# Field-interaction recommender: embedding gathers, three interaction layers, pooled MLP scores

A Trainium2 kernel in raw Bass, and a series of changes to it. Each change is traced through the code, then its result is given.

The kernel gathers 32 embedding rows for each of 2048 samples in 16 tiles of 128, splits every value into three bf16 parts, turns the parts on PE, and runs three interaction layers over 64 blocks of 512 columns, then a small MLP. Layer 0 comes from squares of pairwise field sums. Layers 1 and 2 run as 256 units of four terms: VectorE multiplies rows in `kept` by the current layer input, and PE contracts the products into `accs`, layer 2 trailing layer 1 by `OFF` = 6 units. ScalarE applies the activations and copies at fixed steps (n, i) that PE follows through the same tables, Pool gathers, splits and folds, and SP loads rows and stores results. Counted semaphores order everything: each buffer or PSUM bank is reused after waits that cover its readers.

## The inputs

The reference program's inputs, by name, type and shape:

~~~text
dense_ctx: float32 [2048, 16]
ids: int32 [2048, 32]
tbl_0: float32 [125000, 16]
tbl_1: float32 [12500, 16]
tbl_2: float32 [1000, 16]
tbl_3: float32 [1000, 16]
tbl_4: float32 [12500, 16]
tbl_5: float32 [1250, 16]
tbl_6: float32 [125000, 16]
tbl_7: float32 [12500, 16]
tbl_8: float32 [1000, 16]
tbl_9: float32 [1250, 16]
tbl_10: float32 [1250, 16]
tbl_11: float32 [1000, 16]
tbl_12: float32 [1250, 16]
tbl_13: float32 [1250, 16]
tbl_14: float32 [1250, 16]
tbl_15: float32 [125000, 16]
tbl_16: float32 [1000, 16]
tbl_17: float32 [125000, 16]
tbl_18: float32 [1250, 16]
tbl_19: float32 [12500, 16]
tbl_20: float32 [12500, 16]
tbl_21: float32 [1000, 16]
tbl_22: float32 [1000, 16]
tbl_23: float32 [12500, 16]
tbl_24: float32 [125000, 16]
tbl_25: float32 [12500, 16]
tbl_26: float32 [1250, 16]
tbl_27: float32 [1250, 16]
tbl_28: float32 [1000, 16]
tbl_29: float32 [125000, 16]
tbl_30: float32 [1000, 16]
tbl_31: float32 [12500, 16]
W_top1: float32 [208, 512]
b_top1: float32 [512]
W_top2: float32 [512, 256]
b_top2: float32 [256]
W_top3: float32 [256, 1]
L0_rec_W0: float32 [32, 32, 64]
L0_rec_W1: float32 [32, 64, 64]
L0_rec_W2: float32 [32, 64, 64]
~~~

## The kernel

This version passes the check below.

~~~python
from contextlib import ExitStack
import concourse.bass as bass
import numpy as np
from concourse import mybir
FP32 = mybir.dt.float32
BF16 = mybir.dt.bfloat16
I32 = mybir.dt.int32
U32 = mybir.dt.uint32
ACT = mybir.ActivationFunctionType
ALU = mybir.AluOpType
AXIS = mybir.AxisListType
B, M, D, K = 2048, 32, 16, 64
NB = 128
BT = B // NB
BLK = 512
BLOCKS = B * D // BLK
PAIRS = BLOCKS // 2
H1, H2, ND = 512, 256, 16
ST = 5
GT = 4
UNITS = BLOCKS * GT
OFF = 6
LAST = UNITS + OFF
KEPT = 10
PARTS = [(1, 32, 96), (0, 0, 32), (0, 96, 128)]
BUFS = {1: 3, 2: 2}
MADE = GT
EARLY = 24
WARM = 16
TURN_AT = {1: (1, 3), 2: (3, 0), 4: (0, 0)}
SUMS_AT = {1: [(2, 1), (4, 0), (4, 3), (5, 1), (5, 3)], 2: [(3, 2), (4, 0), (4, 2), (5, 0), (5, 2)]}
L0_AT = {1: [(4, 1), (4, 3), (5, 1), (5, 3), (6, 1)], 2: [(4, 1), (4, 3), (5, 1), (5, 3), (6, 1)]}
X1_AT = {1: (6, 2), 2: (6, 2)}
for later in range(3, PAIRS):
    TURN_AT.setdefault(later, (-1, 1))
    SUMS_AT[later] = [(0, 2) if later == 4 else (0, 0), (1, 1), (2, 2), (4, 0), (4, 3)]
    L0_AT[later] = [(3, 0), (3, 2), (4, 2), (5, 0), (5, 2)]
    X1_AT[later] = (6, 0)
def places(table):
    at = {}
    for p, where in table.items():
        for t, (o, i) in enumerate(where if isinstance(where, list) else [where]):
            at[8 * (p - 1) + o, i] = (p, t)
    return at
TURNS, SUMS, L0S, X1S = (places(table) for table in (TURN_AT, SUMS_AT, L0_AT, X1_AT))
SPLIT_AT = {1: (9, 10), 2: (4, 5)}
for later in range(3, BT):
    SPLIT_AT[later] = (1, 4)
PIECES = 9
GROUPS = [(0, 4), (4, 4), (8, 4), (12, 3), (15, 1)]
LAST_GROUP = len(GROUPS) - 1
def pieces_at():
    at = {}
    for g, (first, tiles) in enumerate(GROUPS[:-1]):
        start = 16 * (first + tiles - 1) + 31
        for q in range(PIECES):
            if g < 3:
                at[start + 8 * (q // 2) + 2 * (q % 2), 2] = (g, q)
            else:
                at[start - 7 + q, 2] = (g, q)
    return at
PIECES_AT = pieces_at()
HALF = BLK // 2
def halved(layer, s):
    return (layer, s) in ((1, 0), (2, BLOCKS - 1))
def tower(nc, dense_t, ids, tables, w_top1, b_top1, w_top2, b_top2, w_top3, w0_pairs, w0_all, w1, w2,
          sel_sums, identity, x0_rows, out):
    with ExitStack() as ctx:
        def sb(name, shape, dt=FP32):
            return ctx.enter_context(nc.sbuf_tensor(name, shape, dt))
        def pb(name, shape):
            return ctx.enter_context(nc.psum_tensor(name, shape, FP32))
        def sem(name):
            return ctx.enter_context(nc.semaphore(name))
        ident_b = sb("ident_b", [128, 128], BF16)
        sums = sb("sums", [128, ST, 128], BF16)
        u = sb("u", [128, ST + 1, K])
        wk = {1: sb("w1s", [128, 16, K]), 2: sb("w2s", [128, 16, K])}
        wt_a = sb("wt_a", [128, H1])
        wt_b = sb("wt_b", [K + ND + 1, H1])
        wt2 = sb("wt2", [128, H1 // 128, H2])
        wt3 = sb("wt3", [128, H2 // 128])
        bt2 = sb("bt2", [128, H2 // 128])
        idx = sb("idx", [128, BT, M], I32)
        emb = [sb(f"emb{i}", [128, M, D]) for i in range(2)]
        parts = sb("parts", [128, D, 4, M], BF16)
        rest = sb("rest", [128, D, M])
        x0 = [sb(f"x0_{i}", [128, 2, BLK], BF16) for i in range(2)]
        sq = [sb(f"sq{i}", [128, 2, BLK]) for i in range(2)]
        prod = {l: sb(f"prod{l}", [128, BUFS[l], GT, BLK]) for l in (1, 2)}
        kept = sb("kept", [128, KEPT, GT, BLK])
        zin = sb("zin", [128, 6, BLK])
        x3f = sb("x3f", [128, 4, BLK])
        x3 = x3f[0:K, :, :]
        fields = [x3f[96:128, 2 * i:2 * i + 2, :] for i in range(2)]
        z12 = sb("z12", [128, 2, 4 * NB])
        z3d = sb("z3d", [K + ND + 1, 2, 4 * NB])
        h1 = sb("h1", [128, H1 // 128, 4 * NB])
        h2 = sb("h2", [128, H2 // 128, 4 * NB])
        y = sb("y", [128, BT])
        y_last = sb("y_last", [1, NB])
        rows = MADE * GT
        flat = prod[1][:, :, :, :].rearrange("p a b n -> p (a b n)")
        pairs_in = flat[:, 0:2 * (ST + 1) * K].rearrange("p (a t k) -> p a t k", a=2, t=ST + 1)
        at = 2 * (ST + 1) * K
        all_in = flat[0:M, at:at + 2 * M * K].rearrange("p (m k) -> p m k", k=K)
        at += 2 * M * K
        wsum = flat[0:M, at:at + K]
        at += K
        ident = flat[:, at:at + 128]
        flat = prod[2][:, :, :, :].rearrange("p a b n -> p (a b n)")
        sums_raw = flat[:, 0:ST * 128].rearrange("p (t c) -> p t c", c=128)
        twice = flat[:, ST * 128:ST * 128 + (ST + 1) * K].rearrange("p (t k) -> p t k", k=K)
        pick = flat[:, 1024:1024 + rows * 64].bitcast(BF16).rearrange("p (b c) -> p b c", c=128)
        xp1 = pb("xp1", [128, BLK])
        accs = pb("accs", [128, 2, BLK])
        acc0 = pb("acc0", [128, BLK])
        wide = pb("wide", [128, 2, BLK])
        xe = pb("xe", [128, 2, BLK])
        xp = {1: xp1[:, :], 2: xe[:, 0, :]}
        exch = xe[:, 1, :]
        s_ids0 = sem("ids_first_loaded")
        s_ids = sem("ids_loaded")
        s_const = sem("consts_loaded")
        s_w0 = sem("w0_loaded")
        s_w12 = sem("w12_loaded")
        s_wtop = sem("wtop_loaded")
        s_early = sem("early_fields_gathered")
        s_gather = [sem(f"gathered{i}") for i in range(2)]
        s_sel = sem("selectors_ready")
        s_dense = [sem(f"dense_loaded{i}") for i in range(2)]
        s_wadd = sem("w0_added")
        s_u = sem("u_ready")
        s_pick = sem("row_selectors_ready")
        s_zero = sem("fourth_place_zero")
        s_high0 = sem("first_high_ready")
        s_rest0 = sem("first_rest_ready")
        s_mid0 = sem("first_middle_ready")
        s_low0 = sem("first_low_ready")
        s_turn0 = sem("first_turned")
        s_x0a = sem("first_block_turned_copied")
        s_x0b = sem("second_block_turned_copied")
        s_sum0 = sem("first_sums_ready")
        s_sq0 = sem("first_squares_ready")
        s_made = sem("row_made")
        s_madea = sem("row_kept_by_act")
        s_madeb = sem("row_kept_by_dve")
        s_high = sem("high_ready")
        s_rest = sem("rest_ready")
        s_mid = sem("middle_ready")
        s_low = sem("low_ready")
        s_wide = sem("wide_ready")
        s_took = sem("wide_taken")
        s_fields0 = sem("first_fields_copied")
        s_l0 = sem("l0_tile_done")
        s_fields = sem("fields_copied")
        s_stored = [sem(f"fields_stored{i}") for i in range(2)]
        s_kept = [sem(f"rows_kept{i}") for i in range(KEPT)]
        s_prod = {1: sem("prod1_ready"), 2: sem("prod2_ready")}
        s_done = {1: sem("unit1_done"), 2: sem("unit2_done")}
        s_x = {1: sem("x1_ready"), 2: sem("x2_ready")}
        s_xz = {1: sem("x1_taken"), 2: sem("x2_taken"), 3: sem("x3_taken")}
        s_zp = sem("z12_pair_added")
        s_zt = sem("z12_folding")
        s_z12 = sem("z12_ready")
        s_z3p = sem("z3_pair_added")
        s_z3t = sem("z3_folding")
        s_z3 = sem("z3_ready")
        s_z3l = sem("z3_last_folding")
        s_ev = sem("event_ready")
        s_taken = sem("event_taken")
        s_out = sem("out_stored")
        sum_banks = [wide, xe, accs, xe, accs]
        row_banks = [wide[:, 0, :], wide[:, 1, :], xe[:, 0, :], xe[:, 1, :], accs[:, 1, :]]
        by_dve = (1, 3)
        early, late = slice(0, EARLY), slice(EARLY, M)
        first_splits = [(slice(0, D), early), (slice(0, D // 2), late), (slice(D // 2, D), late)]
        def act_rows(b):
            return b - sum(r < b for r in by_dve)
        block = ctx.enter_context(nc.Block())
        @block.sync
        def _(sp):
            sp.dma_start(idx[:, 0, :], ids[0:NB, :]).then_inc(s_ids0, 16)
            sp.dma_start(ident, identity).then_inc(s_const, 16)
            sp.dma_start(sums_raw, sel_sums).then_inc(s_const, 16)
            sp.dma_start(idx[:, 1:BT, :], ids[NB:B, :].rearrange("(t p) f -> p t f", p=NB)).then_inc(s_ids, 16)
            for l, w in ((1, w1), (2, w2)):
                for lo, r in ((0, 0), (32, 1), (64, 1), (96, 0)):
                    sp.dma_start(wk[l][lo:lo + 32, :, :],
                                 w.rearrange("(r t) h k -> r h t k", r=2)[r, lo % 64:lo % 64 + 32])\
                        .then_inc(s_w12, 16)
            sp.dma_start(wt_a[:, :], w_top1[0:2 * K, :]).then_inc(s_wtop, 16)
            sp.dma_start(wt_b[0:K + ND, :], w_top1[2 * K:3 * K + ND, :]).then_inc(s_wtop, 16)
            sp.dma_start(wt_b[K + ND:K + ND + 1, :], b_top1.rearrange("(a n) -> a n", a=1)).then_inc(s_wtop, 16)
            sp.dma_start(wt2[:, :, :], w_top2.rearrange("(k p) n -> p k n", p=128)).then_inc(s_wtop, 16)
            sp.dma_start(wt3[:, :], w_top3.rearrange("(k p) n -> p (k n)", p=128),
                         allow_slow_non_contiguous=True).then_inc(s_wtop, 16)
            sp.dma_start(bt2[:, :], b_top2.rearrange("(k p) -> p k", p=128),
                         allow_slow_non_contiguous=True).then_inc(s_wtop, 16)
            def keep_rows(n):
                s, g = n // 4, n % 4
                if n >= KEPT:
                    sp.wait_ge(s_prod[2], n - KEPT + 1)
                for r, lo, hi in PARTS:
                    row = 16 * r + GT * g
                    sp.dma_start(
                        kept[lo:hi, n % KEPT, :, :].rearrange("p a n -> p (a n)"),
                        x0_rows[s // 2, s % 2:s % 2 + 1, row:row + GT, :].rearrange("j m n -> j (m n)")
                        .to_broadcast([hi - lo, GT * BLK])).then_inc(s_kept[n % KEPT], 16)
            def store_y(g):
                first, tiles = GROUPS[g]
                if g < LAST_GROUP:
                    sp.wait_ge(s_taken, 7 * g + 7)
                    sp.dma_start(out.rearrange("(t p) one -> p (t one)", p=NB)[:, first:first + tiles],
                                 y[:, first:first + tiles], allow_slow_non_contiguous=True).then_inc(s_out, 16)
                else:
                    sp.wait_ge(s_taken, 7 * g + 4)
                    sp.dma_start(out.rearrange("b one -> one b")[:, first * NB:B], y_last[:, :]).then_inc(s_out, 16)
            sp.wait_ge(s_fields0, 1)
            sp.dma_start(x0_rows[0].rearrange("j m n -> m j n"), fields[0]).then_inc(s_stored[0], 16)
            for n in range(MADE, UNITS):
                if n % 8 == 0 or n == MADE:
                    p = n // 8
                    sp.wait_ge(s_stored[p % 2], 16 * (p // 2 + 1))
                keep_rows(n)
            for g in range(len(GROUPS)):
                store_y(g)
            sp.wait_ge(s_out, 16 * len(GROUPS))
        @block.gpsimd
        def _(pool):
            def gather(t, lo, hi):
                if lo == 0 and t == 2:
                    pool.wait_ge(s_high0, len(first_splits))
                    pool.wait_ge(s_rest0, len(first_splits))
                elif lo == 0 and t > 2:
                    pool.wait_ge(s_high, t - 2)
                    pool.wait_ge(s_rest, t - 2)
                for m in range(lo, hi):
                    pool.indirect_dma_start(
                        emb[t % 2][:, m, :], None, tables[m],
                        bass.IndirectOffsetOnAxis(ap=idx[:, t, m:m + 1].bitcast(U32), axis=0)
                    ).then_inc(s_early if t == 0 and m < EARLY else s_gather[t % 2], 16)
            def split_rest(t):
                pool.wait_ge(s_high, t)
                pool.tensor_tensor(rest[:, :, :], emb[t % 2][:, :, :].rearrange("p m d -> p d m"),
                                   parts[:, :, 0, :], ALU.subtract).then_inc(s_rest, 1)
            def split_low(t):
                pool.wait_ge(s_mid, t)
                pool.tensor_tensor(parts[:, :, 2, :], rest[:, :, :], parts[:, :, 1, :],
                                   ALU.subtract).then_inc(s_low, 1)
            def z12_pair(pair):
                a = 2 * (pair % 3)
                pool.wait_ge(s_xz[1], 2 * pair + 2)
                pool.wait_ge(s_xz[2], 2 * pair + 2)
                pool.tensor_tensor(zin[:, a, :], zin[:, a, :], zin[:, a + 1, :], ALU.add).then_inc(s_zp, 1)
            def z12_fold(t):
                a, b = 2 * (2 * t % 3), 2 * ((2 * t + 1) % 3)
                pool.wait_ge(s_zp, 2 * t + 2)
                pool.tensor_tensor(zin[:, a, :], zin[:, a, :], zin[:, b, :], ALU.add).then_inc(s_zt, 1)
                pool.wait_ge(s_zt, 2 * t + 1)
                pool.tensor_tensor(zin[:, a, 0:2 * NB], zin[:, a, 0:2 * NB], zin[:, a, 2 * NB:4 * NB],
                                   ALU.add).then_inc(s_zt, 1)
                pool.wait_ge(s_zt, 2 * t + 2)
                g = [i for i, (first, tiles) in enumerate(GROUPS) if first <= t < first + tiles][0]
                c = (t - GROUPS[g][0]) * NB
                if g >= 2:
                    pool.wait_ge(s_ev, 7 * (g - 2) + 4)
                pool.tensor_tensor(z12[:, g % 2, c:c + NB], zin[:, a, 0:NB], zin[:, a, NB:2 * NB],
                                   ALU.add).then_inc(s_z12, 1)
            def z3_pair(pair):
                a = 2 * (pair % 2)
                pool.wait_ge(s_xz[3], 2 * pair + 2)
                pool.tensor_tensor(x3[:, a, :], x3[:, a, :], x3[:, a + 1, :], ALU.add).then_inc(s_z3p, 1)
            def z3_last_but_one():
                pool.wait_ge(s_z3p, PAIRS - 1)
                pool.wait_ge(s_xz[3], BLOCKS - 1)
                pool.tensor_tensor(x3[:, 0, :], x3[:, 0, :], x3[:, 2, :], ALU.add).then_inc(s_z3t, 1)
                pool.wait_ge(s_z3t, 2 * BT - 1)
                pool.tensor_tensor(x3[:, 0, 0:2 * NB], x3[:, 0, 0:2 * NB], x3[:, 0, 2 * NB:4 * NB],
                                   ALU.add).then_inc(s_z3t, 1)
                pool.wait_ge(s_z3t, 2 * BT)
                pool.tensor_tensor(x3[:, 0, 0:NB], x3[:, 0, 0:NB], x3[:, 0, NB:2 * NB], ALU.add).then_inc(s_z3t, 1)
            def z3_fold(t):
                pool.wait_ge(s_z3p, 2 * t + 2)
                pool.tensor_tensor(x3[:, 0, :], x3[:, 0, :], x3[:, 2, :], ALU.add).then_inc(s_z3t, 1)
                pool.wait_ge(s_z3t, 2 * t + 1)
                pool.tensor_tensor(x3[:, 0, 0:2 * NB], x3[:, 0, 0:2 * NB], x3[:, 0, 2 * NB:4 * NB],
                                   ALU.add).then_inc(s_z3t, 1)
                pool.wait_ge(s_z3t, 2 * t + 2)
                g = [i for i, (first, tiles) in enumerate(GROUPS) if first <= t < first + tiles][0]
                c = (t - GROUPS[g][0]) * NB
                if g >= 2:
                    pool.wait_ge(s_ev, 7 * (g - 2) + 4)
                pool.tensor_tensor(z3d[0:K, g % 2, c:c + NB], x3[:, 0, 0:NB], x3[:, 0, NB:2 * NB],
                                   ALU.add).then_inc(s_z3, 1)
            pool.wait_ge(s_ids0, 16)
            gather(0, 0, M)
            pool.wait_ge(s_ids, 16)
            for k, (ready, count) in enumerate(((s_turn0, 2), (s_x[1], 1), (s_prod[1], 4), (s_prod[1], 6))):
                pool.wait_ge(ready, count)
                gather(1, k * M // 4, (k + 1) * M // 4)
            split_rest(1)
            split_low(1)
            done = 0
            for n in range(10, LAST):
                t = n // 16 + 1
                if 2 <= t < BT and n % 16 == SPLIT_AT[t][0] + 1:
                    split_rest(t)
                if 2 <= t < BT and n % 16 == SPLIT_AT[t][1] + 1:
                    split_low(t)
                due = min(13 * (n - 9) // 4, M + 5 * (n - 19) // 2, M + 2 * (n - 5), M * (BT - 2))
                due = max(due, done)
                if due > done:
                    pool.wait_ge(s_prod[1], n)
                for k in range(done, due):
                    gather(2 + k // M, k % M, k % M + 1)
                done = due
                if n % 8 == 2:
                    z12_pair(n // 8 - 1)
                if n % 16 == 2 and n >= 18:
                    z12_fold(n // 16 - 1)
                if n % 8 == 7 and n >= 15 and n // 8 - 1 < PAIRS - 1:
                    z3_pair(n // 8 - 1)
                if n % 16 == 7 and n >= 23 and n // 16 - 1 < BT - 1:
                    z3_fold(n // 16 - 1)
            z3_last_but_one()
        @block.scalar
        def _(act):
            act.dma_start(pairs_in, w0_pairs).then_inc(s_w0, 16)
            act.dma_start(all_in, w0_all).then_inc(s_w0, 16)
            def load_dense(g):
                first, tiles = GROUPS[g]
                if g >= 2:
                    act.wait_ge(s_ev, 7 * (g - 2) + 4)
                act.dma_start(z3d[K:K + ND + 1, g % 2, 0:tiles * NB],
                              dense_t[:, first * NB:(first + tiles) * NB]).then_inc(s_dense[g % 2], 16)
            def split_first_high(k):
                d, m = first_splits[k]
                if k == 0:
                    act.wait_ge(s_early, 16 * EARLY)
                elif k == 1:
                    act.wait_ge(s_gather[0], 16 * (M - EARLY))
                nc.scalar.copy(parts[:, d, 0, m], emb[0][:, m, d].rearrange("p m d -> p d m")).then_inc(s_high0, 1)
            def split_first_mid(k):
                d, m = first_splits[k]
                act.wait_ge(s_rest0, k + 1)
                nc.scalar.copy(parts[:, d, 1, m], rest[:, d, m]).then_inc(s_mid0, 1)
            def first_square(t):
                if t >= 2:
                    act.wait_ge(s_l0, t - 1)
                act.wait_ge(s_sum0, t + 1)
                n = 2 if t < ST - 1 else 1
                nc.scalar.activation(sq[t % 2][:, 0:n, :], sum_banks[t][:, 0:n, :], ACT.Square).then_inc(s_sq0, 1)
            def keep_made(b):
                act.wait_ge(s_made, b + 1)
                nc.scalar.copy(kept[:, b // GT, b % GT, :], row_banks[b % len(row_banks)]).then_inc(s_madea, 1)
            def split_high(t):
                tile0 = M - EARLY if t % 2 == 0 else M
                act.wait_ge(s_gather[t % 2], 16 * (tile0 + M * (t // 2)))
                nc.scalar.copy(parts[:, :, 0, :], emb[t % 2][:, :, :].rearrange("p m d -> p d m"))\
                    .then_inc(s_high, 1)
            def split_mid(t):
                act.wait_ge(s_rest, t)
                nc.scalar.copy(parts[:, :, 1, :], rest[:, :, :]).then_inc(s_mid, 1)
            def take_x0(p):
                act.wait_ge(s_wide, 6 * (p - 1) + 1)
                nc.scalar.copy(x0[p % 2][:, :, :], wide[:, :, :]).then_inc(s_took, 1)
            def square(p, t):
                k = ST * p + t
                if k >= 2:
                    act.wait_ge(s_l0, k - 1)
                act.wait_ge(s_wide, 6 * (p - 1) + 2 + t)
                if t == 0:
                    if p >= 2:
                        act.wait_ge(s_stored[p % 2], 16 * (p // 2))
                    nc.scalar.copy(fields[p % 2], wide[0:M, :, :]).then_inc(s_fields, 1)
                n = 2 if t < ST - 1 else 1
                nc.scalar.activation(sq[k % 2][:, 0:n, :], wide[:, 0:n, :], ACT.Square).then_inc(s_took, 1)
                if t == 0:
                    act.wait_ge(s_fields, p)
                    act.dma_start(x0_rows[p].rearrange("j m n -> m j n"), fields[p % 2])\
                        .then_inc(s_stored[p % 2], 16)
            def take_x1(s):
                j = s % 2
                act.wait_ge(s_l0, ST * (s // 2 + 1))
                if s:
                    act.wait_ge(s_prod[1], 4 * s)
                src = acc0[64 * j:64 * j + 64, :]
                nc.scalar.activation(xp[1][0:64, :], src, ACT.Relu)
                nc.scalar.activation(xp[1][64:128, :], src, ACT.Relu).then_inc(s_x[1], 1)
                if s == 0:
                    for b in range(GT, rows):
                        keep_made(b)
                if s >= 6:
                    act.wait_ge(s_z12, (s - 6) // 4 + 1)
                nc.scalar.activation(zin[0:64, s % 6, :], src, ACT.Relu).then_inc(s_xz[1], 1)
            def take_x2(s):
                act.wait_ge(s_done[1], 4 * s + 4)
                if s:
                    act.wait_ge(s_prod[2], 4 * s)
                if halved(1, s):
                    src = [(accs[64 * c:64 * c + 64, s % 2, 0:HALF], slice(HALF * c, HALF * c + HALF))
                           for c in range(2)]
                else:
                    src = [(accs[0:64, s % 2, :], slice(0, BLK))]
                for half in range(2):
                    for bank, cols in src:
                        last = nc.scalar.activation(xp[2][64 * half:64 * half + 64, cols], bank, ACT.Relu)
                last.then_inc(s_x[2], 1)
                if s >= 6:
                    act.wait_ge(s_z12, (s - 6) // 4 + 1)
                for bank, cols in src:
                    last = nc.scalar.activation(zin[64:128, s % 6, cols], bank, ACT.Relu)
                last.then_inc(s_xz[2], 1)
            def take_x3(s):
                act.wait_ge(s_done[2], 4 * s + 4)
                if s >= 4:
                    act.wait_ge(s_z3, s // 4)
                if halved(2, s):
                    for c in range(2):
                        last = nc.scalar.activation(x3[:, s % 4, HALF * c:HALF * c + HALF],
                                                    accs[64 * c:64 * c + 64, s % 2, 0:HALF], ACT.Relu)
                else:
                    last = nc.scalar.activation(x3[:, s % 4, :], accs[64:128, s % 2, :], ACT.Relu)
                last.then_inc(s_xz[3], 1)
            def take_event(g, e):
                first, tiles = GROUPS[g]
                n = tiles * NB
                act.wait_ge(s_ev, 7 * g + e + 1)
                if e < 4:
                    nc.scalar.activation(h1[:, e, 0:n], exch[:, 0:n], ACT.Relu).then_inc(s_taken, 1)
                elif e < 6:
                    nc.scalar.activation(h2[:, e - 4, 0:n], exch[:, 0:n], ACT.Relu,
                                         bias=bt2[:, e - 4:e - 3]).then_inc(s_taken, 1)
                else:
                    nc.scalar.copy(y[:, first:first + tiles], exch[:, 0:tiles]).then_inc(s_taken, 1)
                if e == 3 and g + 2 < len(GROUPS):
                    load_dense(g + 2)
            def take_last(e):
                act.wait_ge(s_ev, 7 * LAST_GROUP + e + 1)
                if e == 0:
                    nc.scalar.activation(h1[:, :, 0:NB], exch[:, :].rearrange("p (c n) -> p c n", n=NB),
                                         ACT.Relu).then_inc(s_taken, 1)
                elif e < 3:
                    nc.scalar.activation(h2[:, e - 1, 0:NB], wide[:, e - 1, 0:NB], ACT.Relu,
                                         bias=bt2[:, e - 1:e]).then_inc(s_taken, 1)
                else:
                    nc.scalar.copy(y_last[:, :], exch[0:1, 0:NB]).then_inc(s_taken, 1)
            load_dense(0)
            load_dense(1)
            split_first_high(0)
            split_first_mid(0)
            split_first_high(1)
            split_first_high(2)
            split_first_mid(1)
            split_first_mid(2)
            act.wait_ge(s_turn0, 1)
            nc.scalar.copy(x0[0][:, 0, :], wide[:, 0, :]).then_inc(s_x0a, 1)
            for t in range(ST):
                first_square(t)
            for b in range(GT):
                if b not in by_dve:
                    keep_made(b)
            take_x1(0)
            act.wait_ge(s_wtop, 16 * 6)
            for n in range(LAST):
                for i in range(GT):
                    t = n // 16 + 1
                    if i == 1 and t < BT and n % 16 == SPLIT_AT[t][0]:
                        split_high(t)
                    if i == 1 and t < BT and n % 16 == SPLIT_AT[t][1]:
                        split_mid(t)
                    if n % 4 == (OFF - 1) % 4 and i == 0 and 0 <= n - OFF + 1 < UNITS:
                        take_x2((n - OFF + 1) // 4)
                    if n % 4 == (OFF + 4) % 4 and i == 0 and n >= OFF + 4:
                        take_x3((n - OFF - 4) // 4)
                    if (n, i) in TURNS:
                        take_x0(TURNS[n, i][0])
                    if (n, i) in SUMS:
                        square(*SUMS[n, i])
                    if n % 8 == 2 and i == 0 and n + 2 < UNITS:
                        take_x1((n + 2) // 4)
                    if (n, i) in X1S:
                        take_x1(2 * X1S[n, i][0])
                    if (n, i) in PIECES_AT:
                        g, q = PIECES_AT[n, i]
                        if q < 4 or q == 8:
                            take_event(g, min(q, 6))
                        elif q % 2:
                            take_event(g, 4 + (q - 4) // 2)
            take_x3(BLOCKS - 1)
            for e in range(4):
                take_last(e)
        @block.vector
        def _(dve):
            dve.wait_ge(s_const, 16 * 2)
            nc.vector.tensor_copy(sums[:, :, :], sums_raw).then_inc(s_sel, 1)
            nc.vector.tensor_copy(ident_b[:, :], ident).then_inc(s_sel, 1)
            dve.wait_ge(s_sel, 1)
            for c in range(2):
                field = sums[:, ST - 1, M + 16 * c:M + 16 * c + 2 * rows].rearrange("p (a b) -> p b a", a=2)
                nc.vector.tensor_copy(pick[:, :, 64 * c:64 * c + 64].rearrange("p b (a q) -> p b a q", a=2),
                                      field.unsqueeze(3).to_broadcast([128, rows, 2, 32])).then_inc(s_pick, 1)
            nc.vector.memset(parts[:, :, 3, :], 0.0).then_inc(s_zero, 1)
            dve.wait_ge(s_w0, 16 * 2)
            nc.vector.tensor_tensor(twice, pairs_in[:, 0, :, :], pairs_in[:, 1, :, :], ALU.add)\
                .then_inc(s_wadd, 1)
            nc.vector.tensor_reduce(wsum, all_in.rearrange("p m k -> p k m"), AXIS.X, ALU.add).then_inc(s_wadd, 1)
            dve.wait_ge(s_wadd, 2)
            nc.vector.tensor_scalar(u[:, :, :], twice, 0.5, None, ALU.mult).then_inc(s_wadd, 1)
            dve.wait_ge(s_wadd, 3)
            nc.vector.scalar_tensor_tensor(u[0:M, 0, :], wsum, -0.5, twice[0:M, 0, :], ALU.mult, ALU.add)\
                .then_inc(s_u, 1)
            def split_first_rest(k):
                d, m = first_splits[k]
                dve.wait_ge(s_high0, k + 1)
                nc.vector.tensor_tensor(rest[:, d, m], emb[0][:, m, d].rearrange("p m d -> p d m"),
                                        parts[:, d, 0, m], ALU.subtract).then_inc(s_rest0, 1)
            def split_first_low(k):
                d, m = first_splits[k]
                dve.wait_ge(s_mid0, k + 1)
                nc.vector.tensor_tensor(parts[:, d, 2, m], rest[:, d, m], parts[:, d, 1, m],
                                        ALU.subtract).then_inc(s_low0, 1)
            def keep_made(b):
                dve.wait_ge(s_made, b + 1)
                nc.vector.tensor_copy(kept[:, b // GT, b % GT, :], row_banks[b % len(row_banks)])\
                    .then_inc(s_madeb, 1)
            def z3_last():
                dve.wait_ge(s_xz[3], BLOCKS)
                nc.vector.tensor_tensor(x3[:, 3, 0:2 * NB], x3[:, 3, 0:2 * NB], x3[:, 3, 2 * NB:4 * NB],
                                        ALU.add).then_inc(s_z3l, 1)
                dve.wait_ge(s_z3l, 1)
                nc.vector.tensor_tensor(x3[:, 3, 0:NB], x3[:, 3, 0:NB], x3[:, 3, NB:2 * NB],
                                        ALU.add).then_inc(s_z3l, 1)
                dve.wait_ge(s_z3l, 2)
                dve.wait_ge(s_z3t, 2 * BT + 1)
                g = LAST_GROUP
                dve.wait_ge(s_ev, 7 * (g - 2) + 4)
                dve.wait_ge(s_z3, BT - 1)
                nc.vector.tensor_tensor(z3d[0:K, g % 2, 0:NB], x3[:, 3, 0:NB], x3[:, 0, 0:NB],
                                        ALU.add).then_inc(s_z3, 1)
            def products(layer, q):
                if q % 4 == 0:
                    dve.wait_ge(s_x[layer], q // 4 + 1)
                if layer == 1:
                    if q < MADE:
                        dve.wait_ge(s_madea, act_rows(GT * (q + 1)))
                        dve.wait_ge(s_madeb, len(by_dve))
                    else:
                        loads = q // KEPT + (q % KEPT >= MADE)
                        dve.wait_ge(s_kept[q % KEPT], 48 * loads)
                if q >= BUFS[layer]:
                    dve.wait_ge(s_done[layer], q - BUFS[layer] + 1)
                nc.vector.tensor_tensor(prod[layer][:, q % BUFS[layer], :, :], kept[:, q % KEPT, :, :],
                                        xp[layer][:, :].unsqueeze(1).to_broadcast([128, GT, BLK]),
                                        ALU.mult).then_inc(s_prod[layer], 1)
            split_first_rest(0)
            split_first_low(0)
            split_first_rest(1)
            split_first_rest(2)
            split_first_low(1)
            split_first_low(2)
            dve.wait_ge(s_turn0, 2)
            nc.vector.tensor_copy(x0[0][:, 1, :], wide[:, 1, :]).then_inc(s_x0b, 1)
            dve.wait_ge(s_sq0, 1)
            nc.vector.tensor_copy(fields[0], wide[0:M, :, :]).then_inc(s_fields0, 1)
            for b in by_dve:
                keep_made(b)
            for n in range(LAST):
                if n < UNITS:
                    products(1, n)
                if n >= OFF:
                    products(2, n - OFF)
            z3_last()
        @block.tensor
        def _(pe):
            mm = nc.tensor.matmul
            def turn_block(p, j):
                for i in range(4):
                    d = 8 * (p % 2) + 2 * i + j
                    last = mm(wide[:, j, i * NB:(i + 1) * NB], parts[:, d, :, :].rearrange("p a m -> p (a m)"),
                              ident_b[:, :], start=True, stop=True)
                return last
            def turn(p):
                if p == 1:
                    pe.wait_ge(s_low0, 3)
                    pe.wait_ge(s_madea, act_rows(rows))
                else:
                    pe.wait_ge(s_low, p // 2)
                    pe.wait_ge(s_took, 6 * (p - 1))
                turn_block(p, 0)
                turn_block(p, 1).then_inc(s_wide, 1)
            def sum_block(p, t, j, bank):
                for c in range(2):
                    last = mm(bank[64 * c:64 * c + 64, :], sums[:, t, 64 * c:64 * c + 64], x0[p % 2][:, j, :],
                              start=True, stop=True)
                return last
            def sum_last(p, bank):
                for j in range(2):
                    last = mm(bank[64 * j:64 * j + 64, :], sums[:, ST - 1, 0:64], x0[p % 2][:, j, :],
                              start=True, stop=True)
                return last
            def sum_fields(p, t):
                pe.wait_ge(s_took, 6 * (p - 1) + 1 + t)
                if t < ST - 1:
                    sum_block(p, t, 0, wide[:, 0, :])
                    last = sum_block(p, t, 1, wide[:, 1, :])
                else:
                    last = sum_last(p, wide[:, 0, :])
                last.then_inc(s_wide, 1)
            def l0_tile(p, t):
                k = ST * p + t
                if p == 0:
                    pe.wait_ge(s_sq0, t + 1)
                else:
                    pe.wait_ge(s_took, 6 * (p - 1) + 2 + t)
                if t == 0 and p:
                    pe.wait_ge(s_xz[1], 2 * p)
                for j in range(2):
                    w, squares = (u[:, t, :], sq[k % 2][:, j, :]) if t < ST - 1 else \
                        (u[:, t + j, :], sq[k % 2][:, 0, :])
                    last = mm(acc0[64 * j:64 * j + 64, :], w, squares, start=t == 0, stop=t == ST - 1)
                last.then_inc(s_l0, 1)
            def first_sums(t):
                if t == 0:
                    pe.wait_ge(s_x0a, 1)
                elif t >= 3:
                    pe.wait_ge(s_sq0, t - 1)
                if t < ST - 1:
                    sum_block(0, t, 0, sum_banks[t][:, 0, :])
                    if t == 0:
                        pe.wait_ge(s_x0b, 1)
                    last = sum_block(0, t, 1, sum_banks[t][:, 1, :])
                else:
                    last = sum_last(0, sum_banks[t][:, 0, :])
                last.then_inc(s_sum0, 1)
            def make_row(b):
                r = b - len(row_banks)
                if r >= 0 and r in by_dve:
                    pe.wait_ge(s_madeb, by_dve.index(r) + 1)
                elif r >= 0:
                    pe.wait_ge(s_madea, act_rows(r + 1))
                bank = row_banks[b % len(row_banks)]
                for c in range(2):
                    last = mm(bank[64 * c:64 * c + 64, :], pick[:, b, 64 * c:64 * c + 64], x0[0][:, 0, :],
                              start=True, stop=True)
                last.then_inc(s_made, 1)
            def contract(layer, q, i):
                t = GT * (q % 4) + i
                s = q // 4
                if i == 0:
                    pe.wait_ge(s_prod[layer], q + 1)
                if t == 0 and s >= 2:
                    pe.wait_ge(s_xz[layer + 1], s - 1)
                if t == 0 and (layer, s) in ((2, 0), (2, BLOCKS - 1)):
                    pe.wait_ge(s_xz[2], s + 1)
                if halved(layer, s):
                    for c in range(2):
                        last = mm(accs[64 * c:64 * c + 64, s % 2, 0:HALF], wk[layer][:, t, :],
                                  prod[layer][:, q % BUFS[layer], i, HALF * c:HALF * c + HALF],
                                  start=t == 0, stop=t == 15)
                else:
                    last = mm(accs[64 * (layer - 1):64 * layer, s % 2, :], wk[layer][:, t, :],
                              prod[layer][:, q % BUFS[layer], i, :], start=t == 0, stop=t == 15)
                if i == GT - 1:
                    last.then_inc(s_done[layer], 1)
            def h1_rows(g, q, at):
                n = GROUPS[g][1] * NB
                for src, w in ((z12[:, g % 2, 0:n], wt_a), (z3d[:, g % 2, 0:n], wt_b)):
                    for c in range(2):
                        col = 128 * q + 64 * c
                        last = mm(exch[64 * c:64 * c + 64, at:at + n], w[:, col:col + 64], src,
                                  start=w is wt_a, stop=w is wt_b)
                return last
            def h2_rows(g, j, bank, steps):
                n = GROUPS[g][1] * NB
                for k in steps:
                    for c in range(2):
                        col = 128 * j + 64 * c
                        last = mm(bank[64 * c:64 * c + 64, 0:n], wt2[:, k, col:col + 64], h1[:, k, 0:n],
                                  start=k == 0, stop=k == 3)
                return last
            def y_rows(g):
                for t in range(GROUPS[g][1]):
                    for k in range(2):
                        for c in range(2):
                            b = t * NB + 64 * c
                            last = mm(exch[64 * c:64 * c + 64, t:t + 1], h2[:, k, b:b + 64],
                                      wt3[:, k:k + 1], start=k == 0, stop=k == 1)
                return last
            def sums_ready(g):
                first, tiles = GROUPS[g]
                pe.wait_ge(s_dense[g % 2], 16 * (g // 2 + 1))
                pe.wait_ge(s_z12, first + tiles)
                pe.wait_ge(s_z3, first + tiles)
            def piece(g, q):
                if q < 4 or q % 2 == 0:
                    e = 7 * g + (q if q < 4 else q // 2 + 2)
                    if e:
                        pe.wait_ge(s_taken, e)
                if q == 0:
                    sums_ready(g)
                if q < 4:
                    h1_rows(g, q, 0).then_inc(s_ev, 1)
                elif q < 8:
                    last = h2_rows(g, (q - 4) // 2, exch, (0, 1) if q % 2 == 0 else (2, 3))
                    if q % 2:
                        last.then_inc(s_ev, 1)
                else:
                    y_rows(g).then_inc(s_ev, 1)
            pe.wait_ge(s_sel, 2)
            pe.wait_ge(s_pick, 2)
            pe.wait_ge(s_zero, 1)
            pe.wait_ge(s_u, 1)
            pe.wait_ge(s_early, 16 * EARLY)
            for k in range(WARM):
                if k == WARM - 2:
                    pe.wait_ge(s_low0, 2)
                    for j in range(2):
                        turn_block(0, j).then_inc(s_turn0, 1)
                mm(acc0[:, 0:(ST + 1) * K], u[:, 0:2, :].rearrange("p t k -> p (t k)"),
                   u[:, :, :].rearrange("p t k -> p (t k)"), start=True, stop=True)
            for t in range(3):
                first_sums(t)
            l0_tile(0, 0)
            first_sums(3)
            l0_tile(0, 1)
            first_sums(4)
            l0_tile(0, 2)
            pe.wait_ge(s_fields0, 1)
            pe.wait_ge(s_sq0, 4)
            for b in range(GT):
                make_row(b)
            l0_tile(0, 3)
            l0_tile(0, 4)
            for b in range(GT, 9):
                make_row(b)
            pe.wait_ge(s_w12, 16 * 8)
            pe.wait_ge(s_wtop, 16 * 6)
            for n in range(LAST):
                if n == 0:
                    for b in range(9, 12):
                        make_row(b)
                elif n == 1:
                    for b in range(12, rows):
                        make_row(b)
                for i in range(GT):
                    if n < UNITS:
                        contract(1, n, i)
                    if n >= OFF:
                        contract(2, n - OFF, i)
                    if (n, i) in TURNS:
                        turn(TURNS[n, i][0])
                    if (n, i) in SUMS:
                        sum_fields(*SUMS[n, i])
                    if (n, i) in L0S:
                        l0_tile(*L0S[n, i])
                    if (n, i) in PIECES_AT:
                        piece(*PIECES_AT[n, i])
            g = LAST_GROUP
            pe.wait_ge(s_taken, 7 * g)
            sums_ready(g)
            for q in range(4):
                last = h1_rows(g, q, q * NB)
            last.then_inc(s_ev, 1)
            pe.wait_ge(s_taken, 7 * g + 1)
            for j in range(2):
                h2_rows(g, j, wide[:, j, :], range(4)).then_inc(s_ev, 1)
            pe.wait_ge(s_taken, 7 * g + 3)
            for k in range(2):
                last = mm(exch[0:1, 0:NB], wt3[:, k:k + 1], h2[:, k, 0:NB], start=k == 0, stop=k == 1)
            last.then_inc(s_ev, 1)
def kernel(**inputs):
    import numpy as _np
    import concourse.bacc as _bacc
    from concourse import mybir as _mybir
    from concourse.bass_utils import run_bass_kernel_spmd as _run
    nc = _bacc.Bacc("TRN2", target_bir_lowering=False, num_devices=1)
    arrays = {}
    def dram(name, a):
        a = _np.ascontiguousarray(a)
        arrays[f"in_{name}"] = a
        return nc.dram_tensor(f"in_{name}", a.shape, _mybir.dt.from_np(a.dtype), kind="ExternalInput").ap()
    args = {n: dram(n, inputs[n]) for n in inputs if n not in ("dense_ctx", "L0_rec_W0")}
    p = _np.arange(128)[:, None, None]
    t = _np.arange(ST)[None, :, None]
    q = _np.arange(128)[None, None, :]
    shift = _np.where(4 * t + q // M <= M // 2, 4 * t + q // M, 0)
    sel_sums = (((p % M == q % M) | (p % M == (q % M + shift) % M)) & (p < 3 * M)).astype(_np.float32)
    w0 = _np.asarray(inputs["L0_rec_W0"])
    w0_pairs = _np.zeros((128, 2, ST + 1, K), _np.float32)
    for s in range(M // 2 + 1):
        for a in range(M):
            for row, tile in ((s % 4 * M + a, s // 4), (64 + a, ST))[:1 + (s // 4 == ST - 1)]:
                w0_pairs[row, 0, tile] = w0[a, (a + s) % M]
                if s < M // 2:
                    w0_pairs[row, 1, tile] = w0[(a + s) % M, a]
    w0_all = _np.concatenate([w0, w0.transpose(1, 0, 2)], axis=1)
    dense_t = _np.concatenate([_np.asarray(inputs["dense_ctx"]).T, _np.ones((1, B), _np.float32)])
    x0_rows = nc.dram_tensor("x0_rows", (PAIRS, 2, M, BLK), FP32, kind="Internal").ap()
    out = nc.dram_tensor("out_0", (B, 1), FP32, kind="ExternalOutput").ap()
    tower(nc, dram("dense_t", dense_t), args["ids"], [args[f"tbl_{f}"] for f in range(M)],
          args["W_top1"], args["b_top1"], args["W_top2"], args["b_top2"], args["W_top3"],
          dram("w0_pairs", w0_pairs), dram("w0_all", w0_all), args["L0_rec_W1"], args["L0_rec_W2"],
          dram("sel_sums", sel_sums),
          dram("identity", _np.eye(128, dtype=_np.float32)), x0_rows, out)
    r = _run(nc, [arrays], core_ids=[0])
    return r.results[0]["out_0"]
~~~

## The check

Each version is built for the chip and then run in the instruction-level simulator with its race detector on. The run must end, and the outputs must be finite and agree with the reference within bounds. A version can fail by a data race (a PSUM bank conflict among them), a semaphore race, a deadlock, NaN or inf, wrong values, a read of memory that it has not written, or a refusal by the build. The simulator fills memory that was never written with NaN and refuses most reads of bytes that still belong to an earlier tile.

## Change 1, to the kernel above

~~~diff
--- before.py
+++ after.py
@@ -43,24 +43,29 @@
             at[8 * (p - 1) + o, i] = (p, t)
     return at
 TURNS, SUMS, L0S, X1S = (places(table) for table in (TURN_AT, SUMS_AT, L0_AT, X1_AT))
-SPLIT_AT = {1: (9, 10), 2: (4, 5)}
+SPLIT_AT = {1: (8, 8), 2: (4, 5)}
 for later in range(3, BT):
     SPLIT_AT[later] = (1, 4)
+MID_TILE = {1: 2}
 PIECES = 9
-GROUPS = [(0, 4), (4, 4), (8, 4), (12, 3), (15, 1)]
+GROUPS = [(2 * g, 2) for g in range(7)] + [(14, 1), (15, 1)]
 LAST_GROUP = len(GROUPS) - 1
+WIDEST = 2 * NB
 def pieces_at():
     at = {}
     for g, (first, tiles) in enumerate(GROUPS[:-1]):
-        start = 16 * (first + tiles - 1) + 31
+        ready = 16 * (first + tiles - 1) + 31
         for q in range(PIECES):
-            if g < 3:
-                at[start + 8 * (q // 2) + 2 * (q % 2), 2] = (g, q)
+            if g < LAST_GROUP - 2:
+                at[ready + (4 * q if q < 8 else 30), 2] = (g, q)
+            elif g == LAST_GROUP - 2:
+                at[ready + q, 2] = (g, q)
             else:
-                at[start - 7 + q, 2] = (g, q)
+                at[ready - 5 + q, 2] = (g, q)
     return at
 PIECES_AT = pieces_at()
 HALF = BLK // 2
+X2S = {(4 * s + (OFF - 1 if s else OFF - 2), 0): s for s in range(BLOCKS)}
 def halved(layer, s):
     return (layer, s) in ((1, 0), (2, BLOCKS - 1))
 def tower(nc, dense_t, ids, tables, w_top1, b_top1, w_top2, b_top2, w_top3, w0_pairs, w0_all, w1, w2,
@@ -93,10 +98,10 @@
         x3f = sb("x3f", [128, 4, BLK])
         x3 = x3f[0:K, :, :]
         fields = [x3f[96:128, 2 * i:2 * i + 2, :] for i in range(2)]
-        z12 = sb("z12", [128, 2, 4 * NB])
-        z3d = sb("z3d", [K + ND + 1, 2, 4 * NB])
-        h1 = sb("h1", [128, H1 // 128, 4 * NB])
-        h2 = sb("h2", [128, H2 // 128, 4 * NB])
+        z12 = sb("z12", [128, 2, WIDEST])
+        z3d = sb("z3d", [K + ND + 1, 2, WIDEST])
+        h1 = sb("h1", [128, H1 // 128, WIDEST])
+        h2 = sb("h2", [128, H2 // 128, WIDEST])
         y = sb("y", [128, BT])
         y_last = sb("y_last", [1, NB])
         rows = MADE * GT
~~~

The change cuts the top layers into nine smaller groups with a new piece schedule, narrows their buffers to `WIDEST`, moves tile 1's split earlier, and defines `MID_TILE` and `X2S`. Two things are to be checked: whether `PIECES_AT` holds every piece of every group once and in order, and whether each reused half of `z12` and `z3d` has been read before it is rewritten.

Groups 0 to 5 hold two tiles and have `ready` = 47, 79, 111, 143, 175 and 207. Their keys are `ready` + 0, 4, ..., 28 and then `ready` + 30, so group 0 ends at 77 before group 1 begins at 79, and group 5 ends at 237. Group 6 takes 239 to 247. Group 7 has `ready` = 255 and takes 250 to 258, below `LAST` = 262. These are 72 distinct keys, rising with the piece number, and PE and ScalarE read the same table.

Half `g % 2` of `z12` and `z3d` is read by `h1_rows` in pieces 0 to 3, and piece 3 raises `s_ev` to 7 * g + 4. The Trainium skill's TensorE page states that matmuls complete in program order, so that count covers every read. `z12_fold`, `z3_fold`, `z3_last` and `load_dense` wait for `7 * (g - 2) + 4` before they rewrite the half. The folds that group g - 2's pieces wait for are of tiles before group g, so this wait closes no circle. `SPLIT_AT[1]` = (8, 8) runs `split_high(1)` and then `split_mid(1)` at (8, 1). Pool's last gathers of tile 1 need `s_prod[1]` at 6, from VectorE unit 5, and its `split_rest(1)` needs `s_high` at 1, which `split_high(1)` raises. Nothing reads `MID_TILE` or `X2S` yet. Two tiles fill columns 0 to 255, exactly `WIDEST`.

Verdict: it passes the check.

Result: the version passed the check.

## Change 2, on top of change 1

~~~diff
--- before.py
+++ after.py
@@ -27,9 +27,9 @@
 MADE = GT
 EARLY = 24
 WARM = 16
-TURN_AT = {1: (1, 3), 2: (3, 0), 4: (0, 0)}
-SUMS_AT = {1: [(2, 1), (4, 0), (4, 3), (5, 1), (5, 3)], 2: [(3, 2), (4, 0), (4, 2), (5, 0), (5, 2)]}
-L0_AT = {1: [(4, 1), (4, 3), (5, 1), (5, 3), (6, 1)], 2: [(4, 1), (4, 3), (5, 1), (5, 3), (6, 1)]}
+TURN_AT = {1: (1, 3), 2: (2, 0), 4: (0, 0)}
+SUMS_AT = {1: [(2, 1), (4, 0), (4, 3), (5, 1), (5, 3)], 2: [(2, 2), (3, 1), (4, 0), (4, 3), (5, 2)]}
+L0_AT = {1: [(4, 1), (4, 3), (5, 1), (5, 3), (6, 1)], 2: [(3, 3), (4, 1), (4, 3), (5, 2), (6, 0)]}
 X1_AT = {1: (6, 2), 2: (6, 2)}
 for later in range(3, PAIRS):
     TURN_AT.setdefault(later, (-1, 1))
@@ -473,10 +473,10 @@
                     t = n // 16 + 1
                     if i == 1 and t < BT and n % 16 == SPLIT_AT[t][0]:
                         split_high(t)
-                    if i == 1 and t < BT and n % 16 == SPLIT_AT[t][1]:
+                    if t < BT and n % 16 == SPLIT_AT[t][1] and i == MID_TILE.get(t, 1):
                         split_mid(t)
-                    if n % 4 == (OFF - 1) % 4 and i == 0 and 0 <= n - OFF + 1 < UNITS:
-                        take_x2((n - OFF + 1) // 4)
+                    if (n, i) in X2S:
+                        take_x2(X2S[n, i])
                     if n % 4 == (OFF + 4) % 4 and i == 0 and n >= OFF + 4:
                         take_x3((n - OFF - 4) // 4)
                     if (n, i) in TURNS:
~~~

The change moves pair 2's turn, four of its sums and its layer-0 tiles earlier, and makes ScalarE place `split_mid` by `MID_TILE` and `take_x2` by `X2S`. Two things are to be checked: whether `s_low` can reach the count that `turn(2)` awaits before ScalarE blocks in `take_x0(2)`, and whether `take_x2(0)` at its new step finds `s_done[1]` complete and `xe[:, 0, :]` free.

`turn(2)` now stands at (10, 0) and waits for `s_low` at 1 and `s_took` at 6. ScalarE runs `split_high(1)` at (8, 1) and, with `MID_TILE` = {1: 2}, `split_mid(1)` at (8, 2). Between them Pool's `split_rest(1)` needs only `s_high`, and `split_low(1)` then needs only `s_mid`. Both ScalarE steps precede `take_x0(2)` at (10, 0). The sixth `s_took` comes from `square(1, 4)` at (5, 3). For the next reuse of `acc0`, `l0_tile(2, 0)` at (11, 3) waits for `s_xz[1]` at 4, given by `take_x1(3)` at (10, 0).

`X2S` differs from the old rule only for block 0, which moves from (5, 0) to (4, 0). `take_x2(0)` waits for `s_done[1]` at 4, raised by `contract(1, 3, 3)` in PE step 3, and PE needs nothing of ScalarE past step 2 to get there. `xe[:, 0, :]` last held made row 12, which `take_x1(0)` copied out through `keep_made` before the loop. `contract(2, 0, 0)` waits for `s_xz[2]` at 1 before it overwrites the bank just read.

Verdict: it passes the check.

Result: the version passed the check.

## Change 3, on top of change 2

~~~diff
--- before.py
+++ after.py
@@ -28,8 +28,8 @@
 EARLY = 24
 WARM = 16
 TURN_AT = {1: (1, 3), 2: (2, 0), 4: (0, 0)}
-SUMS_AT = {1: [(2, 1), (4, 0), (4, 3), (5, 1), (5, 3)], 2: [(2, 2), (3, 1), (4, 0), (4, 3), (5, 2)]}
-L0_AT = {1: [(4, 1), (4, 3), (5, 1), (5, 3), (6, 1)], 2: [(3, 3), (4, 1), (4, 3), (5, 2), (6, 0)]}
+SUMS_AT = {1: [(2, 1), (3, 3), (4, 1), (4, 3), (5, 1)], 2: [(2, 2), (3, 1), (4, 0), (4, 3), (5, 2)]}
+L0_AT = {1: [(4, 0), (4, 2), (5, 0), (5, 2), (5, 3)], 2: [(3, 3), (4, 1), (4, 3), (5, 2), (6, 0)]}
 X1_AT = {1: (6, 2), 2: (6, 2)}
 for later in range(3, PAIRS):
     TURN_AT.setdefault(later, (-1, 1))
@@ -65,7 +65,12 @@
     return at
 PIECES_AT = pieces_at()
 HALF = BLK // 2
-X2S = {(4 * s + (OFF - 1 if s else OFF - 2), 0): s for s in range(BLOCKS)}
+def x2_at():
+    at = {}
+    for s in range(BLOCKS):
+        at[(4, 0) if s == 0 else (4 * s + OFF - 2, 3) if s % 2 == 0 else (4 * s + OFF - 1, 0)] = s
+    return at
+X2S = x2_at()
 def halved(layer, s):
     return (layer, s) in ((1, 0), (2, BLOCKS - 1))
 def tower(nc, dense_t, ids, tables, w_top1, b_top1, w_top2, b_top2, w_top3, w0_pairs, w0_all, w1, w2,
@@ -301,9 +306,7 @@
             pool.wait_ge(s_ids0, 16)
             gather(0, 0, M)
             pool.wait_ge(s_ids, 16)
-            for k, (ready, count) in enumerate(((s_turn0, 2), (s_x[1], 1), (s_prod[1], 4), (s_prod[1], 6))):
-                pool.wait_ge(ready, count)
-                gather(1, k * M // 4, (k + 1) * M // 4)
+            gather(1, 0, M)
             split_rest(1)
             split_low(1)
             done = 0
@@ -567,7 +570,7 @@
             split_first_low(2)
             dve.wait_ge(s_turn0, 2)
             nc.vector.tensor_copy(x0[0][:, 1, :], wide[:, 1, :]).then_inc(s_x0b, 1)
-            dve.wait_ge(s_sq0, 1)
+            dve.wait_ge(s_sum0, 1)
             nc.vector.tensor_copy(fields[0], wide[0:M, :, :]).then_inc(s_fields0, 1)
             for b in by_dve:
                 keep_made(b)
~~~

The change moves four of pair 1's sums, its layer-0 tiles and the `take_x2` of even blocks from 2 on earlier, ungates tile 1's gathers, and gates the first `fields[0]` copy on `s_sum0`. Two things are to be checked: whether VectorE's copy from `wide` is properly ordered against the other engines' accesses of those banks, and whether `take_x2` for even blocks meets its `s_done[1]` and `s_prod[2]` waits without a cycle.

`first_sums(0)` writes both banks of `wide`, and its last matmul raises `s_sum0` to 1. ScalarE's `first_square(0)` waits for that count and reads `wide[:, 0:2, :]` on partitions 0 to 127. VectorE's copy into `fields[0]` reads `wide[0:M, :, :]`, the same two banks on partitions 0 to 31, and its wait is now `dve.wait_ge(s_sum0, 1)`, the same count.

ScalarE's latest tie to VectorE at that read is `s_x0b`, which PE awaited inside `first_sums(0)`; that covers the copy of `wide[:, 1, :]`, the instruction before. The waits on `s_fields0` stand in SP and PE. After `s_sum0` = 1 the two reads are free to run together in one bank and quadrant. The Trainium skill's PSUM page counts two reads by different engines as a collision, and colliding reads return wrong data.

Even blocks from 2 on take `take_x2` at (4 * s + 4, 3). Its `s_done[1]` count comes from PE step 4 * s + 3, and its `s_prod[2]` count from VectorE step 4 * s + 5, which needs `take_x1(s + 1)` at ScalarE step 4 * s + 2. That place closes; the bank does not.

Verdict: it fails with a data race.

Result: the version failed with a data race.

~~~text
PsumBankConflict: PSUM bank conflict (core 0): Activation READ(wide) and the earlier DVE READ(wide) both use PSUM bank 4, partitions 0-31, and nothing orders them: the earlier instruction is DVE instruction #17 and engine Activation is only synchronized with DVE instructions through #16. Two engines may not access one 2048-byte PSUM bank within the same 32-partition quadrant at the same time, reads included and whether or not their bytes overlap (here partitions 0-31 on DVE and 0-127 on Activation): the bank is one single-ported RAM per partition and the hardware does not arbitrate. On trn2 the NEFF runs to completion and NRT reports TRAINIUM_NC_ERROR_TYPE_PSUM_COLLISION (NRT_EXEC_COMPLETED_WITH_ERR, code 1004), a colliding read can return corrupted data and a colliding Activation or DVE write is mostly dropped; measured for every pairing of a PE write, an Activation read or write and a DVE read or write in one block, clean across quadrants and across banks. Order the two with a semaphore wait, or put them on different banks. (neuron-cc's scheduler fences such pairs, in a pass concourse does not run; Tile serializes the accesses to each PSUM bank.)
[cut]
~~~

## Change 4, to the kernel above

~~~diff
--- before.py
+++ after.py
@@ -27,9 +27,9 @@
 MADE = GT
 EARLY = 24
 WARM = 16
-TURN_AT = {1: (1, 3), 2: (3, 0), 4: (0, 0)}
-SUMS_AT = {1: [(2, 1), (4, 0), (4, 3), (5, 1), (5, 3)], 2: [(3, 2), (4, 0), (4, 2), (5, 0), (5, 2)]}
-L0_AT = {1: [(4, 1), (4, 3), (5, 1), (5, 3), (6, 1)], 2: [(4, 1), (4, 3), (5, 1), (5, 3), (6, 1)]}
+TURN_AT = {1: (1, 3), 2: (2, 0), 4: (0, 0)}
+SUMS_AT = {1: [(2, 1), (4, 0), (4, 3), (5, 1), (5, 3)], 2: [(2, 2), (3, 1), (4, 0), (4, 3), (5, 2)]}
+L0_AT = {1: [(4, 1), (4, 3), (5, 1), (5, 3), (6, 1)], 2: [(3, 3), (4, 1), (4, 3), (5, 2), (6, 0)]}
 X1_AT = {1: (6, 2), 2: (6, 2)}
 for later in range(3, PAIRS):
     TURN_AT.setdefault(later, (-1, 1))
~~~

The change moves pair 2's turn to unit 10 and reschedules that pair's sums and layer-0 tiles, leaving `SPLIT_AT` as it was. Two things are to be checked: whether `l0_tile(2, 0)` starts on `acc0` only after `take_x1(3)` has finished with it, and whether the `s_low` count that `turn(2)` awaits can be reached before ScalarE waits on `s_wide` in `take_x0(2)`.

`l0_tile(2, 0)` now stands at (11, 3) and, before its first matmul, runs `pe.wait_ge(s_xz[1], 2 * p)`, a count of 4. The fourth increment is attached to the last activation of `take_x1(3)`, which is its final read of `acc0`. The start of pair 2's sum on that bank stays ordered.

`TURN_AT[2]` = (2, 0) gives the key (10, 0). ScalarE's table for tile 1 is still (9, 10): `split_high(1)` at (9, 1), `split_mid(1)` at (10, 1). At (10, 0) ScalarE reaches `take_x0(2)` and waits for `s_wide` at 6 * 1 + 1 = 7. `turn(1)` and pair 1's five sums have raised it to 6.

The seventh increment is on the last matmul of `turn(2)`. PE stands before it at `pe.wait_ge(s_low, p // 2)`, with `s_low` at 0 and 1 wanted. Pool's `split_low(1)` would raise `s_low`, but it waits for `s_mid` at 1. ScalarE would raise `s_mid` in `split_mid(1)` at (10, 1), one slot behind the `s_wide` wait that holds it. ScalarE waits for PE, PE for Pool, Pool for ScalarE.

Verdict: it deadlocks.

Result: the version deadlocked.

~~~text
DeadlockException: Deadlock detected!
simulate(): machine quiescent with 7 timeline(s) still parked — deadlock:
  Core 0: PE waits for PL, PL waits for ACT, ACT waits for PE.
  Core 0: PE is stuck at I-6816 (EventSemaphore, just before kernel.py:581): low_ready (Sem131) is 0 and must be >= 1. PL I-1320 (TensorTensor, kernel.py:249) would add 1, but PL is stuck at it; 14 more instructions would add to it.
  Core 0: PL is stuck at I-1320 (TensorTensor, kernel.py:249): middle_ready (Sem130) is 0 and must be >= 1. ACT I-3438 (TensorCopy, kernel.py:364) would add 1, but comes 5 instructions after I-3431, where ACT is stuck; 14 more instructions would add to it.
[cut]
~~~

## Change 5, on top of change 1

~~~diff
--- before.py
+++ after.py
@@ -65,7 +65,12 @@
     return at
 PIECES_AT = pieces_at()
 HALF = BLK // 2
-X2S = {(4 * s + (OFF - 1 if s else OFF - 2), 0): s for s in range(BLOCKS)}
+def x2_at():
+    at = {}
+    for s in range(BLOCKS):
+        at[(4, 0) if s == 0 else (4 * s + OFF - 2, 3) if s % 2 == 0 else (4 * s + OFF - 1, 0)] = s
+    return at
+X2S = x2_at()
 def halved(layer, s):
     return (layer, s) in ((1, 0), (2, BLOCKS - 1))
 def tower(nc, dense_t, ids, tables, w_top1, b_top1, w_top2, b_top2, w_top3, w0_pairs, w0_all, w1, w2,
@@ -98,10 +103,10 @@
         x3f = sb("x3f", [128, 4, BLK])
         x3 = x3f[0:K, :, :]
         fields = [x3f[96:128, 2 * i:2 * i + 2, :] for i in range(2)]
-        z12 = sb("z12", [128, 2, WIDEST])
-        z3d = sb("z3d", [K + ND + 1, 2, WIDEST])
-        h1 = sb("h1", [128, H1 // 128, WIDEST])
-        h2 = sb("h2", [128, H2 // 128, WIDEST])
+        z12 = sb("z12", [128, 2, 4 * NB])
+        z3d = sb("z3d", [K + ND + 1, 2, 4 * NB])
+        h1 = sb("h1", [128, H1 // 128, 4 * NB])
+        h2 = sb("h2", [128, H2 // 128, 4 * NB])
         y = sb("y", [128, BT])
         y_last = sb("y_last", [1, NB])
         rows = MADE * GT
@@ -301,9 +306,7 @@
             pool.wait_ge(s_ids0, 16)
             gather(0, 0, M)
             pool.wait_ge(s_ids, 16)
-            for k, (ready, count) in enumerate(((s_turn0, 2), (s_x[1], 1), (s_prod[1], 4), (s_prod[1], 6))):
-                pool.wait_ge(ready, count)
-                gather(1, k * M // 4, (k + 1) * M // 4)
+            gather(1, 0, M)
             split_rest(1)
             split_low(1)
             done = 0
@@ -473,10 +476,10 @@
                     t = n // 16 + 1
                     if i == 1 and t < BT and n % 16 == SPLIT_AT[t][0]:
                         split_high(t)
-                    if i == 1 and t < BT and n % 16 == SPLIT_AT[t][1]:
+                    if t < BT and n % 16 == SPLIT_AT[t][1] and i == MID_TILE.get(t, 1):
                         split_mid(t)
-                    if n % 4 == (OFF - 1) % 4 and i == 0 and 0 <= n - OFF + 1 < UNITS:
-                        take_x2((n - OFF + 1) // 4)
+                    if (n, i) in X2S:
+                        take_x2(X2S[n, i])
                     if n % 4 == (OFF + 4) % 4 and i == 0 and n >= OFF + 4:
                         take_x3((n - OFF - 4) // 4)
                     if (n, i) in TURNS:
~~~

The change schedules `take_x2` through `x2_at`, places `split_mid` by `MID_TILE`, issues tile 1's gathers at once, and restores the top-layer buffers to `4 * NB` columns. Two things are to be checked: whether VectorE can reach the `s_prod[2]` count that an even block's `take_x2` awaits while ScalarE is held there, and whether `emb[1]` is free for all of tile 1's gathers.

For even s from 2 on, `take_x2(s)` sits at (4 * s + 4, 3) and waits for `s_done[1]` at 4 * s + 4 and `s_prod[2]` at 4 * s. PE gives the former in step 4 * s + 3. The latter is `products(2, 4 * s - 1)`, VectorE step 4 * s + 5. On the way VectorE needs `s_x[1]` at s + 2, from `take_x1(s + 1)` at ScalarE step 4 * s + 2, `s_x[2]` at s, from `take_x2(s - 1)` at (4 * s + 1, 0), and `s_done[2]` at 4 * s - 2, from PE step 4 * s + 3. SP loads row 4 * s + 5 once `s_prod[2]` is 4 * s - 4. Every supplier lies before the ScalarE step that is held.

Tile 1's gathers are the first writers of `emb[1]`, and `pool.wait_ge(s_ids, 16)` covers their indices. `split_high(1)` at (8, 1) waits for 512, all 32 gathers of 16, and `split_mid(1)` at (8, 2) follows Pool's `split_rest(1)`. Tile 3, the next writer, waits for `s_high` and `s_rest` at 1. Two-tile groups use 256 of the 512 buffer columns.

Verdict: it passes the check.

Result: the version passed the check.

## Change 6, on top of change 5

~~~diff
--- before.py
+++ after.py
@@ -27,9 +27,9 @@
 MADE = GT
 EARLY = 24
 WARM = 16
-TURN_AT = {1: (1, 3), 2: (3, 0), 4: (0, 0)}
-SUMS_AT = {1: [(2, 1), (4, 0), (4, 3), (5, 1), (5, 3)], 2: [(3, 2), (4, 0), (4, 2), (5, 0), (5, 2)]}
-L0_AT = {1: [(4, 1), (4, 3), (5, 1), (5, 3), (6, 1)], 2: [(4, 1), (4, 3), (5, 1), (5, 3), (6, 1)]}
+TURN_AT = {1: (1, 3), 2: (2, 0), 4: (0, 0)}
+SUMS_AT = {1: [(2, 1), (3, 3), (4, 1), (4, 3), (5, 1)], 2: [(2, 2), (3, 1), (4, 0), (4, 3), (5, 2)]}
+L0_AT = {1: [(4, 0), (4, 2), (5, 0), (5, 2), (5, 3)], 2: [(3, 3), (4, 1), (4, 3), (5, 2), (6, 0)]}
 X1_AT = {1: (6, 2), 2: (6, 2)}
 for later in range(3, PAIRS):
     TURN_AT.setdefault(later, (-1, 1))
@@ -54,14 +54,12 @@
 def pieces_at():
     at = {}
     for g, (first, tiles) in enumerate(GROUPS[:-1]):
-        ready = 16 * (first + tiles - 1) + 31
+        start = 16 * (first + tiles - 1) + 31
         for q in range(PIECES):
-            if g < LAST_GROUP - 2:
-                at[ready + (4 * q if q < 8 else 30), 2] = (g, q)
-            elif g == LAST_GROUP - 2:
-                at[ready + q, 2] = (g, q)
+            if g < 3:
+                at[start + 8 * (q // 2) + 2 * (q % 2), 2] = (g, q)
             else:
-                at[ready - 5 + q, 2] = (g, q)
+                at[start - 7 + q, 2] = (g, q)
     return at
 PIECES_AT = pieces_at()
 HALF = BLK // 2
@@ -103,10 +101,10 @@
         x3f = sb("x3f", [128, 4, BLK])
         x3 = x3f[0:K, :, :]
         fields = [x3f[96:128, 2 * i:2 * i + 2, :] for i in range(2)]
-        z12 = sb("z12", [128, 2, 4 * NB])
-        z3d = sb("z3d", [K + ND + 1, 2, 4 * NB])
-        h1 = sb("h1", [128, H1 // 128, 4 * NB])
-        h2 = sb("h2", [128, H2 // 128, 4 * NB])
+        z12 = sb("z12", [128, 2, WIDEST])
+        z3d = sb("z3d", [K + ND + 1, 2, WIDEST])
+        h1 = sb("h1", [128, H1 // 128, WIDEST])
+        h2 = sb("h2", [128, H2 // 128, WIDEST])
         y = sb("y", [128, BT])
         y_last = sb("y_last", [1, NB])
         rows = MADE * GT
~~~

The change moves pair 1's and pair 2's sums and layer-0 tiles and pair 2's turn, returns `pieces_at` to its earlier formula, and sizes the top-layer buffers by `WIDEST`. Two things are to be checked: whether `PIECES_AT` keeps every piece of all nine groups under distinct, ordered keys, and whether `turn(2)` at unit 10 can get its `s_low` count from splits already issued.

`GROUPS` still has seven groups of two tiles and two of one, while `pieces_at` uses `start + 8 * (q // 2) + 2 * (q % 2)` for g < 3. Group 0 has `start` = 16 * 1 + 31 = 47, so piece 8 gets key 79. Group 1 has `start` = 16 * 3 + 31 = 79, so piece 0 gets key 79 and replaces it. Groups 1 and 2 collide at 111 in the same way, later.

Pieces 0 to 7 of group 0 contain four `h1_rows` events and two `h2_rows` events, so `s_ev` and `s_taken` reach 6. At (79, 2) PE runs `piece(1, 0)`, where e = 7, and waits for `s_taken` at 7. ScalarE runs `take_event(1, 0)` at that key and waits for `s_ev` at 7 + 0 + 1 = 8. PE can raise `s_ev` only past its wait, and ScalarE can raise `s_taken` only past its own.

`turn(2)` at (10, 0) wants `s_low` at 1. `split_high(1)` at (8, 1) and `split_mid(1)` at (8, 2) precede ScalarE's `take_x0(2)`, and Pool's two splits answer them. That place holds, and the loop runs on to unit 79.

Verdict: it deadlocks.

Result: the version deadlocked.

~~~text
DeadlockException: Deadlock detected!
simulate(): machine quiescent with 8 timeline(s) still parked — deadlock:
  Core 0: PE waits for ACT, ACT waits for PE.
  Core 0: PE is stuck at I-8104 (EventSemaphore, just before kernel.py:678): event_taken (Sem166) is 6 and must be >= 7. ACT I-3917 (Activation, kernel.py:437) would add 1, but ACT is stuck at it; 49 more instructions would add to it.
  Core 0: ACT is stuck at I-3917 (Activation, kernel.py:437): event_ready (Sem165) is 6 and must be >= 8. PE I-8109 (Matmult, kernel.py:678) would add 1, but comes 5 instructions after I-8104, where PE is stuck; 49 more instructions would add to it.
[cut]
~~~
